# A change to a kernel

A Trainium2 kernel in raw Bass. Each change is traced through the code before it is run; then its result is given, and at the end why.

## The inputs

From the reference program:

~~~python
kernel_name = 'mk_flamingo_gated_d2_seqx_r4_f7f04f'
~~~

The reference program's inputs, by name, type and shape:

~~~text
x: float32 [1, 2048, 256]
ctx_1024: float32 [1, 1601, 256]
mask_BxS2_bf1: bool [1, 1601]
g_xattn: float32 [2]
g_ffn: float32 [2]
L0_xattn_gm: float32 [256]
L0_xattn_bm: float32 [256]
L0_xattn_gl: float32 [256]
L0_xattn_bl: float32 [256]
L0_xattn_Wq: float32 [256, 1024]
L0_xattn_Wk: float32 [256, 1024]
L0_xattn_Wv: float32 [256, 1024]
L0_xattn_Wo: float32 [1024, 256]
L0_ffn_W1: float32 [1024, 256]
L0_ffn_b1: float32 [1024]
L0_ffn_W2: float32 [256, 1024]
L0_ffn_b2: float32 [256]
L0_ffn_scale: float32 []
L1_xattn_Wq: float32 [256, 256]
L1_xattn_bq: float32 [256]
L1_xattn_Wk: float32 [256, 256]
L1_xattn_bk: float32 [256]
L1_xattn_Wv: float32 [256, 256]
L1_xattn_bv: float32 [256]
L1_xattn_Wo: float32 [256, 256]
L1_xattn_bo: float32 [256]
L1_ffn_wqkv: float32 [2, 256, 1536]
L1_ffn_q_scale: float32 [2, 64]
L1_ffn_k_scale: float32 [2, 64]
L1_ffn_wo: float32 [2, 512, 256]
L1_ffn_ln_g: float32 [2, 256]
L1_ffn_ln_b: float32 [2, 256]
L1_ffn_w1: float32 [2, 256, 1364]
L1_ffn_b1: float32 [2, 1364]
L1_ffn_w2: float32 [2, 682, 256]
L1_ffn_b2: float32 [2, 256]
~~~

## The kernel

This version passes the check below. Parts that the changes do not touch are left out, as marked.

~~~python
import numpy as np
import concourse.bass as bass
from concourse import mybir
from contextlib import ExitStack
fp32 = mybir.dt.float32
fp16 = mybir.dt.float16
bf16 = mybir.dt.bfloat16
fp32r = mybir.dt.float32r
int32 = mybir.dt.int32
ALU = mybir.AluOpType
ACT = mybir.ActivationFunctionType
AX = mybir.AxisListType
P = 128
S, D = 2048, 256
CTX = 1601
ST = S // P
CT = -(-CTX // P)
CLAST = CTX - (CT - 1) * P
DK = D // P
EPS = 1e-5
BANK = 512
AH, AD = 16, 64
PAIRS = AH // 2
KT = CT + ST
KEYS = KT * P
LAT0 = CT * P
MASKED = -60000.0
# ... lines 28 to 47 left out
class Memory:
    def __init__(self, nc, ctx):
        self.nc, self.ctx, self.sems, self.free = nc, ctx, {}, []
        self.X = self.sbuf("X", [P, ST, D])
        self.ident = self.sbuf("ident", [P, P])
        self.gate = self.sbuf("gate", [P, 4])
        self.mean = self.sbuf("mean", [P, ST])
        self.rstd = self.sbuf("rstd", [P, ST])
        self.PS = ctx.enter_context(nc.psum_tensor("PS", [P, 8, BANK], fp32))
    def sbuf(self, name, shape, dtype=fp32):
        return self.ctx.enter_context(self.nc.sbuf_tensor(name, shape, dtype))
    def sem(self, name):
        self.sems[name] = self.free.pop() if self.free else self.ctx.enter_context(self.nc.semaphore(name))
        return self.sems[name]
    def give_back(self, prefix, sp):
        ended = [self.sems.pop(name) for name in list(self.sems) if name.startswith(prefix)]
# ... lines 64 to 82 stand in the diff
        sb = lambda n, s, d=fp32: own.enter_context(nc.sbuf_tensor(f"{name}_{n}", s, d))
        stats = sb("stats", [P, T, 6])
        work = sb("work", [P, 8, T])
        mean, rstd = m.mean[:, 0:T], m.rstd[:, 0:T]
        stats_done, step = m.sem(f"{sems}_stats"), m.sem(f"{sems}_step")
        root_wanted, root_done = m.sem(f"{sems}_rootw"), m.sem(f"{sems}_root")
        with nc.Block() as block:
            if loads:
                @block.sync
                def _(sp):
                    loads(sp)
            @block.vector
            def _(dve):
                for t in range(T):
                    nc.vector.bn_stats(stats[:, t, :], src[:, t, :]).then_inc(stats_done, 1)
                dve.wait_ge(stats_done, T)
                me, mo = stats[:, :, 1], stats[:, :, 4]
                qe, qo = stats[:, :, 2], stats[:, :, 5]
                done = [0]
                def chain(ins):
                    done[0] += 1
                    ins.then_inc(step, 1)
                    dve.wait_ge(step, done[0])
# ... lines 106 to 129 left out
            def _(act):
                nc.scalar.preload_act_table(ACT.Sqrt)
                for i in range(2 if twice else 1):
                    act.wait_ge(root_wanted, i + 1)
                    nc.scalar.activation(work[:, 7, :], work[:, 6, :], ACT.Sqrt).then_inc(root_done, 1)
def layernorm_transposed(nc, m, name, src, dst, dst0, groups, affine=None, twice=False, sems=None, loads=None):
    token_statistics(nc, m, name, src, groups * 4, twice, sems, loads)
    sems = sems or name
    with ExitStack() as own:
        staged = [own.enter_context(nc.sbuf_tensor(f"{name}_staged{i}", [P, 4, D], fp32)) for i in range(2)]
        normed, transposed, moved = m.sem(f"{sems}_normed"), m.sem(f"{sems}_tr"), m.sem(f"{sems}_mv")
        with nc.Block() as block:
            @block.vector
            def _(dve):
                for g in range(groups):
                    if g >= 2:
                        dve.wait_ge(transposed, g - 1)
                    for j in range(4):
                        t = g * 4 + j
                        last = nc.vector.tensor_scalar(staged[g % 2][:, j, :], src[:, t, :], m.mean[:, t:t + 1],
                                                       m.rstd[:, t:t + 1], ALU.subtract, ALU.mult)
                    last.then_inc(normed, 1)
            @block.scalar
            def _(act):
                for g in range(groups):
                    act.wait_ge(transposed, g + 1)
                    for k in range(DK):
                        out = dst[:, k, g * BANK + dst0:(g + 1) * BANK + dst0]
                        bank = m.PS[:, 2 * g + k, :]
                        if affine is None:
                            ins = nc.scalar.activation(out, bank, ACT.Copy)
                        else:
                            ins = nc.scalar.activation(out, bank, ACT.Identity, scale=affine[0][:, k:k + 1],
                                                       bias=affine[1][:, k:k + 1])
                    ins.then_inc(moved, 1)
            @block.tensor
            def _(pe):
                for g in range(groups):
                    pe.wait_ge(normed, g + 1)
                    for k in range(DK):
                        for j in range(4):
                            last = nc.tensor.transpose(m.PS[:, 2 * g + k, j * P:(j + 1) * P],
                                                       staged[g % 2][:, j, k * P:(k + 1) * P], m.ident[:])
                    last.then_inc(transposed, 1)
def score_maxima_dve(nc, m, dve, spans, partial, negated, at, row, scored, reduced, base_s, base_r):
    with dve.Fori(0, ST) as t:
        for s, (c0, n) in enumerate(spans):
# ... lines 177 to 182 left out
            nc.vector.tensor_reduce(out, m.PS[:, -(-n // BANK) - 1, 0:w], AX.X, ALU.max).then_inc(reduced, 1)
    dve.wait_ge(reduced, base_r + ST * len(spans))
    nc.vector.tensor_reduce(negated[:], partial[:].rearrange("p s a t -> p t (s a)"), AX.X, ALU.max,
                            negate=True).then_inc(reduced, 1)
    dve.wait_ge(scored, base_s + (ST * len(spans) + 1))
# ... lines 188 to 238 stand in the diff
        probs = [sb(f"probs{i}", [P, 2 * BANK]) for i in range(4)]
        prob_sums = [sb(f"prob_sums{i}", [P, 2 * BANK]) for i in range(2)]
        ones = sb("ones", [P, AD])
        wqkv = [sb(f"w{n}", [P, DK, P]) for n in "qkv"]
        wo = sb("wo", [P, D])
        heads_outT = sb("heads_outT", [P, S])
        inverse, half = sb("inverse", [P, BANK]), sb("half", [P, BANK])
        squares = [[sb(f"squares{j}{i}", [P, BANK], bf16) for i in range(4)] for j in range(2)]
        head_ones = sb("head_ones", [P, 32], bf16)
        peaks, top, bound = sb("peaks", [P, 3]), sb("top", [1, 3]), sb("bound", [1, 1])
# ... lines 249 to 263 stand in the diff
        STEPS = CHUNKS * KT
        MIXES = ST // 2
        SCALE = AD ** -0.5
# ... lines 267 to 278 stand in the diff
            if n == EARLY_AT and i == 0:
                return EARLY
            return UNIT_AT.get(n, ()) if i + 1 < PAIRS else ()
        def units_before(n):
            return len(EARLY) + sum(len(units) for at, units in UNIT_AT.items() if at < n)
# ... lines 284 to 289 left out
        projected, split_hi, unit_free = (m.sem(f"a_{n}") for n in ("projected", "hi", "unit_free"))
        scored, exped, applied, summed = (m.sem(f"a_{n}") for n in ("scored", "exped", "applied", "summed"))
        totalled, inverted, block_out = (m.sem(f"a_{n}") for n in ("totalled", "inverted", "block_out"))
        held = m.sem("a_held")
        halved, heads_done = m.sem("a_halved"), m.sem("a_heads_done")
        mixed, added = (m.sem(f"a_{n}") for n in ("mixed", "added"))
        squared, normed, peaked, peaks_turned, topped, bounded = (
            m.sem(f"a_{n}") for n in ("squared", "normed", "peaked", "peaks_turned", "topped", "bounded"))
# ... lines 298 to 303 stand in the diff
        with nc.Block() as block:
# ... lines 305 to 321 stand in the diff
                    if u == 0:
                        pe.wait_ge(w_loaded, (i + 1) * 48)
                    if u < NORMS:
                        c0, n = kcols[u] if u < NKU else (LAT0 + (u - NKU) * BANK, BANK)
                        w = wqkv[1] if u < NKU else wqkv[0]
# ... lines 327 to 336 left out
                    last.then_inc(projected, 1)
                def norm(i, g, e):
# ... lines 339 to 347 left out
                def turn_peaks(i):
                    pe.wait_ge(peaked, (i + 1) * 3)
                    for c in range(3):
                        last = nc.tensor.matmul(m.PS[0:1, TOTAL, c * P:(c + 1) * P], peaks[:, c:c + 1], m.ident[:],
                                                start=True, stop=True)
                    last.then_inc(peaks_turned, 1)
# ... lines 354 to 421 left out
                def steps(i, e, first, last_pair, guarded):
                    score(i, 0, e, guarded)
                    score(i, 1, e, guarded)
                    for n in range(STEPS):
# ... lines 426 to 454 left out
                        if n in TOTAL_AT:
                            if not last_pair:
                                pe.wait_ge(unit_free, (i + 1) * UNITS + units_before(n))
                                pe.wait_ge(peaked, (i + 1) * 3 + norms_before(n))
                                if n > TURN_AT:
                                    pe.wait_ge(bounded, i + 2)
                            pe.wait_ge(added, i * MIXES)
                            total(i, TOTAL_AT[n])
                    if i + 2 < PAIRS:
                        pe.wait_ge(unit_free, (i + 2) * UNITS)
                        for u, bank in zip(EARLY, (UNIT, TOTAL)):
                            project(i + 2, u, bank)
                def pair(i, e, first, last_pair):
                    bits = pe.value_load(bound[0:1, 0:1].bitcast(int32))
                    pe.wait_ge(unit_free, (i + 1) * UNITS)
                    with pe.If(bits > SAFE_BITS):
                        maxima(i, e)
                        steps(i, e, first, last_pair, True)
                    with pe.Else():
# ... lines 474 to 491 stand in the diff
                    if u >= 4:
                        pe.wait_ge(added, (PAIRS - 1) * MIXES + (u - 3))
# ... lines 494 to 502 stand in the diff
                    else:
                        c0 = (u - NKU) * BANK
                        nc.scalar.activation(Q_hi[e][:, c0:c0 + BANK], m.PS[:, bank, :], ACT.Copy,
                                             scale=SCALE).then_inc(split_hi, 1)
                def square(i, u, e):
                    act.wait_ge(split_hi, i * NORMS + (u + 1))
                    g = u // 4
                    if i * 3 + g > 1:
                        act.wait_ge(normed, i * 3 + g - 1)
                    c0, n = kcols[u] if u < NKU else ((u - NKU) * BANK, BANK)
                    hi = K_hi[e] if u < NKU else Q_hi[e]
                    nc.scalar.activation(squares[(3 * e + g) % 2][u % 4][:, 0:n], hi[:, c0:c0 + n], ACT.Square).then_inc(squared, 1)
                def take_half(i, c):
                    act.wait_ge(applied, i * STEPS + (c + 1) * KT)
                    act.wait_ge(block_out, i * CHUNKS + c)
                    nc.scalar.activation(half[:], m.PS[:, PVB, :], ACT.Copy).then_inc(halved, 1)
                def pair(i, e, first, last_pair):
                    for n in range(STEPS):
# ... lines 521 to 525 left out
                        nc.scalar.activation(probs[n % 4][:], m.PS[:, b0:b0 + 2, :].rearrange("p b c -> p (b c)"),
                                             ACT.Exp).then_inc(exped, 1)
# ... lines 528 to 532 left out
                        if n == 0 and not first and not last_pair:
                            for u in EARLY:
                                square(i + 1, u, 1 - e)
                        for u in units_at(i, n - 4):
                            if u < NORMS:
                                square(i + 1, u, 1 - e)
                    take_half(i, CHUNKS - 1)
# ... lines 540 to 556 stand in the diff
                                                       K_hi[e][:, c0:c0 + n], ALU.subtract)
                    elif u < NORMS:
                        c0 = (u - NKU) * BANK
                        last = nc.vector.scalar_tensor_tensor(
                            out=Q_lo[e][:, c0:c0 + BANK], in0=m.PS[:, bank, :], scalar=SCALE,
# ... lines 562 to 568 left out
                    last.then_inc(unit_free, 1)
                def peak(i, g):
                    dve.wait_ge(normed, i * 3 + (g + 1))
                    nc.vector.tensor_reduce(peaks[:, g:g + 1], m.PS[:, TOTAL, :], AX.X, ALU.max).then_inc(peaked, 1)
                def bound_of(i):
                    dve.wait_ge(peaks_turned, i + 1)
                    nc.vector.tensor_reduce(top[:], m.PS[0:1, TOTAL, 0:3 * P].rearrange("p (c n) -> p c n", n=P),
                                            AX.X, ALU.max).then_inc(topped, 1)
                    dve.wait_ge(topped, i + 1)
                    nc.vector.scalar_tensor_tensor(out=bound[:], in0=top[:, 0:1], scalar=top[:, 1:2],
                                                   in1=top[:, 2:3], op0=ALU.max, op1=ALU.mult).then_inc(bounded, 1)
# ... lines 580 to 593 left out
                def add(i, u, bank):
# ... lines 595 to 611 left out
                def pair(i, e, first, last_pair):
# ... lines 613 to 624 left out
                    for n in range(STEPS):
# ... lines 626 to 628 left out
                        if n in INVERT_AT:
                            c, j = INVERT_AT[n]
                            if c < CHUNKS - 1:
                                if c == 2 and j == 0 and not last_pair:
                                    dve.wait_ge(bounded, i + 2)
# ... lines 634 to 641 left out
                                add(i - 1, u, bank)
                        for u, bank in zip(units_at(i, n - 2), (UNIT, TOTAL)):
                            take_unit(i + 1, u, 1 - e, bank)
                        if n - 2 in NORM_AT and not last_pair:
                            peak(i + 1, NORM_AT[n - 2])
# ... lines 647 to 660 stand in the diff
                for u in range(MIXES):
                    add(PAIRS - 1, u, u % 4)
H = 1024
HT = H // P
def lora_ffn(nc, m, w1_d, b1_d, w2_d, b2_d, scale_d):
    with ExitStack() as own:
        sb = lambda n, s, d=fp32: own.enter_context(nc.sbuf_tensor(f"b_{n}", s, d))
        yT = sb("yT", [P, DK, S])
        W1T, W2T = sb("W1T", [P, DK, H]), sb("W2T", [P, HT, D])
        b1, b2, scale = sb("b1", [P, HT]), sb("b2", [P, 2, D]), sb("scale", [P, 1])
        loaded, first_done, rows_in = m.sem("b_loaded"), m.sem("b_first"), m.sem("b_rows")
        def loads(sp):
            sp.dma_start(W1T[:], w1_d).then_inc(loaded, 16)
            sp.dma_start(W2T[:], w2_d).then_inc(loaded, 16)
            sp.dma_start(b1[:], b1_d).then_inc(loaded, 16)
# ... lines 676 to 683 left out
            def _(sp):
                sp.wait_ge(first_done, 1)
                sp.dma_start(rows[:], first[1:17, :]).then_inc(rows_in, 16)
# ... lines 687 to 728 left out
            def _(pool):
                pool.wait_ge(w_hi, 1)
                for t in range(HT):
                    cols = slice(t * P, (t + 1) * P)
                    take_lo(nc.gpsimd, W1_lo[:, :, cols], W1T[:, :, cols], W1_hi[:, :, cols]).then_inc(w_split, 1)
                pool.wait_ge(w_hi, 2)
                take_lo(nc.gpsimd, W2_lo[:], W2T[:], W2_hi[:]).then_inc(w_split, 1)
# ... lines 736 to 811 left out
        sb = lambda n, s, d=fp32: own.enter_context(nc.sbuf_tensor(f"{name}_{n}", s, d))
# ... lines 813 to 835 left out
            def _(act):
                for g in range(ST // 4):
                    for k in range(DK):
                        act.wait_ge(turned, 2 * g + k + 1)
                        nc.scalar.activation(srcT[:, k, g * BANK:(g + 1) * BANK], m.PS[:, 2 * g + k, :],
                                             ACT.Copy).then_inc(moved, 1)
# ... lines 842 to 852 left out
def narrow_attention(nc, m, ctxT_d, wq_d, wk_d, wv_d, wo_d, bqk_d, bv_d, bo_d, q_parts, k_parts):
    SCALE = CH_D ** -0.5
    with ExitStack() as own:
        sb = lambda n, s, d=fp32: own.enter_context(nc.sbuf_tensor(f"c_{n}", s, d))
# ... lines 857 to 859 left out
        with ExitStack() as inner:
            si = lambda n, s, d=fp32: inner.enter_context(nc.sbuf_tensor(f"c_{n}", s, d))
            V = si("V", [P, CT, CH_HEADS, 32])
            xT = si("xT", [P, DK, S])
            with ExitStack() as proj:
                sp_ = lambda n, s, d=fp32: proj.enter_context(nc.sbuf_tensor(f"c_{n}", s, d))
# ... lines 866 to 881 left out
                projected, acted, split_hi, used = (m.sem(f"c_{n}") for n in ("projected", "acted", "hi", "used"))
# ... lines 883 to 896 left out
                    def _(sp):
                        for qk, n_used in ((1, NU // 2), (0, NU)):
                            sp.wait_ge(used, n_used)
                            parts = k_parts if qk else q_parts
                            sp.dma_start(parts[0], hi[qk][:]).then_inc(kept, 16)
                            sp.dma_start(parts[1], lo[qk][:]).then_inc(kept, 16)
                        sp.wait_ge(kept, 64)
# ... lines 904 to 1155 left out
LH, LD = 8, 64
# ... lines 1157 to 1160 left out
V_RING, K_RING, Z_RING = 6, 4, 3
RAW, W1_PARTS, W2_PARTS = 3, 6, 3
SPLIT_AT = range(2, 2 + W1_PARTS + W2_PARTS)
SCORE_BANK, QK_BANK, V_BANK, OUT_BANK = 3, 0, 2, 7
# ... lines 1165 to 1173 left out
        self.masks, self.wo = sb("masks", [P, 2, 2 * P]), sb("wo", [P, 4, D])
        self.w1_hi, self.w1_lo = sb("w1_hi", [P, DK, 2, GT, P]), sb("w1_lo", [P, DK, 2, GT, P])
        self.w2_hi, self.w2_lo = sb("w2_hi", [P, GT, D]), sb("w2_lo", [P, GT, D])
        self.raw = [sb(f"raw{i}", [P, BANK]) for i in range(RAW)]
        self.b1, self.b2, self.aff = sb("b1", [P, 2, GT]), sb("b2", [P, 2, D]), sb("aff", [P, 2, DK])
# ... lines 1179 to 1190 left out
        raw = wm.raw[part % RAW]
# ... lines 1192 to 1200 left out
        sb = lambda n, sh, d=fp32: own.enter_context(nc.sbuf_tensor(f"{name}_{n}", sh, d))
        wqkv, tables, scales, masks, wo = wm.wqkv, wm.tables, wm.scales, wm.masks, wm.wo
# ... lines 1203 to 1209 left out
        scores, probs = sb("scores", [P, LH, 2 * P]), sb("probs", [P, LH, 2 * P])
# ... lines 1211 to 1220 left out
            def _(sp):
                load_ffn(sp, wm, w, l, s)
# ... lines 1223 to 1360 left out
                def square(w):
                    after(act, "qk_projected", base + w + 1)
                    after(act, "summed", base + w)
                    nc.scalar.activation(squares[:].rearrange("p h d -> p (h d)"),
                                         m.PS[:, QK_BANK:QK_BANK + 2, :].rearrange("p b c -> p (b c)"),
                                         ACT.Square).then_inc(s["squared"], 1)
# ... lines 1367 to 1375 left out
                def root(w):
                    after(act, "summed", base + w + 1)
                    nc.scalar.activation(norms[:, 1, :], norms[:, 0, :], ACT.Sqrt).then_inc(s["rooted"], 1)
# ... lines 1379 to 1530 left out
def shifted_ffn(nc, m, name, Z, shift, wm, tables, after_it, l, s):
    base = l * CH
    with ExitStack() as own:
        sb = lambda n, sh, d=fp32: own.enter_context(nc.sbuf_tensor(f"{name}_{n}", sh, d))
        w1_hi, w1_lo, w2_hi, w2_lo = wm.w1_hi, wm.w1_lo, wm.w2_hi, wm.w2_lo
        b1, b2, aff = wm.b1, wm.b2, wm.aff
        shifted = [sb(f"shifted{i}", [P, 4, D]) for i in range(2)]
        stats, work = sb("stats", [P, 4, 6]), sb("work", [P, 8, 4])
        mean, rstd = sb("mean", [P, 4]), sb("rstd", [P, 4])
# ... lines 1540 to 1548 left out
        with nc.Block() as block:
            @block.sync
            def _(sp):
                if after_it:
                    load_attention(sp, wm, tables, after_it, s)
            @block.gpsimd
            def _(pool):
                def copy_first_half(c):
                    after(pool, "h_turned", base + c - 1)
                    nc.gpsimd.tensor_copy(shifted[c % 2][:, :, 0:P], Z[:, 4 * c:4 * c + 4, 0:P]).then_inc(s["first_half"], 1)
                for c in range(CH):
                    copy_first_half(c)
# ... lines 1561 to 1623 left out
                def root(c):
                    act.wait_ge(s["root_wanted"], base + c + 1)
                    nc.scalar.activation(work[:, 7, :], work[:, 6, :], ACT.Sqrt).then_inc(s["root_done"], 1)
# ... lines 1627 to 1661 left out
            def _(dve):
                steps = [0]
                def chain(ins):
                    steps[0] += 1
                    ins.then_inc(s["step"], 1)
                    dve.wait_ge(s["step"], l * CH * LN_STEPS + steps[0])
# ... lines 1668 to 1685 left out
                def stage(c):
                    dve.wait_ge(s["root_done"], base + c + 1)
                    chain(nc.vector.reciprocal(rstd[:], work[:, 7, :]))
                    for j in range(4):
                        x = shifted[c % 2][:, j, :]
                        last = nc.vector.tensor_scalar(x, x, mean[:, j:j + 1], rstd[:, j:j + 1], ALU.subtract, ALU.mult)
                    last.then_inc(s["staged"], 1)
# ... lines 1693 to 1698 left out
                def gate(c, t):
# ... lines 1700 to 1744 left out
def local_transformer(nc, m, tables, layers, out_d):
    s = {n: m.sem(f"d_{n}") for n in ATTENTION_SIGNALS + FFN_SIGNALS}
    with ExitStack() as own:
        sb = lambda n, sh: own.enter_context(nc.sbuf_tensor(f"d_{n}", sh, fp32))
# ... lines 1749 to 1756 left out
            def _(dve):
                for t in range(ST):
                    nc.vector.tensor_scalar(Z[:, t, :], m.X[:, t, :], m.mean[:, t:t + 1], m.rstd[:, t:t + 1],
                                            ALU.subtract, ALU.mult)
            @block.gpsimd
            def _(pool):
                nc.gpsimd.memset(shift[:], 0.0).then_inc(shift_cleared, 1)
                pool.wait_ge(shift_cleared, 1)
                nc.gpsimd.tensor_copy(shift[:, 0, 1:P], m.ident[:, 0:P - 1])
                nc.gpsimd.tensor_copy(shift[:, 1, 0:1], m.ident[:, P - 1:P])
# ... lines 1767 to 1771 left out
        with nc.Block() as block:
            @block.vector
            def _(dve):
                for c in range(4):
                    x = m.X[:, 4 * c:4 * c + 4, :].rearrange("p t d -> p (t d)")
                    nc.vector.scalar_tensor_tensor(out=x, in0=Z[:, 4 * c:4 * c + 4, :].rearrange("p t d -> p (t d)"),
                                                   scalar=m.gate[:, 3:4], in1=x, op0=ALU.mult,
                                                   op1=ALU.add).then_inc(mixed_in, 1)
            @block.sync
            def _(sp):
                for c in range(4):
                    sp.wait_ge(mixed_in, c + 1)
                    sp.dma_start(out_d[4 * c * P:4 * (c + 1) * P, :].rearrange("(t p) d -> p t d", p=P),
                                 m.X[:, 4 * c:4 * c + 4, :]).then_inc(stored, 16)
                sp.wait_ge(stored, 64)
LAYER_INPUTS = ("wqkv", "scales", "wo", "w1", "b1", "w2", "b2", "aff")
def flamingo_blocks(nc, d):
    q_parts = [nc.dram_tensor(f"q_part{i}", (P, DK, S), fp16, kind="Internal").ap() for i in range(2)]
    k_parts = [nc.dram_tensor(f"k_part{i}", (P, DK, CTX), fp16, kind="Internal").ap() for i in range(2)]
# ... lines 1791 to 1798 stand in the diff
        local_transformer(nc, m, dict(rotary=d["rotary"], masks=d["masks"]), layers, d["out"])
def rotary_tables():
    f = np.float32
    half = np.arange(0, LD, 2, dtype=f)
# ... lines 1803 to 1807 left out
    scale = np.tile((base[None, :] ** power[:, None]).astype(f), 2)
# ... lines 1809 to 1811 left out
def window_masks():
    i, j = np.arange(P)[:, None], np.arange(P)[None, :]
    big = np.float32(-1e30)
    mask = np.zeros((P, 2, 2 * P), np.float32)
# ... lines 1816 to 1819 left out
def lay_out(a):
    rows = lambda w, n: w.reshape(n, P, -1).transpose(1, 0, 2)
    col = lambda v: v.reshape(-1, P).T
    twice = lambda v: np.stack([v, v])
# ... lines 1824 to 1829 stand in the diff
        d[f"l0x_w{n}"] = a[f"L0_xattn_W{n}"].reshape(DK, P, PAIRS, P).transpose(2, 1, 0, 3)
    d["l0x_wo"] = a["L0_xattn_Wo"].reshape(PAIRS, P, D)
    d["l0f_w1"], d["l0f_b1"] = rows(a["L0_ffn_W1"].T, DK), col(a["L0_ffn_b1"])
    d["l0f_w2"], d["l0f_b2"] = rows(a["L0_ffn_W2"].T, HT), twice(a["L0_ffn_b2"])
# ... lines 1834 to 1838 left out
    for l in range(DEPTH):
# ... lines 1840 to 1845 left out
        layer = dict(wqkv=rows(g("wqkv"), DK), scales=np.stack([np.stack(qk_scales), np.stack([swapped(v) for v in qk_scales])]),
                     wo=rows(g("wo"), INNER // P), w1=w1.reshape(DK, P, 2, GT, P).transpose(1, 0, 2, 3, 4),
                     b1=b1.reshape(2, GT, P).transpose(2, 0, 1), w2=rows(w2, GT), b2=twice(g("b2")),
                     aff=np.stack([col(g("ln_g")), col(g("ln_b"))], 1))
# ... lines 1850 to 1862 left out
~~~

## The check

Each version is built for the chip and then run in the instruction-level simulator with its race detector on. The run must end, and the outputs must be finite and agree with the reference within bounds. A version can fail by a data race, a semaphore race, a deadlock, NaN or inf, wrong values, a read of memory that it has not written, or a refusal by the build. The simulator fills memory that was never written with NaN and refuses most reads of bytes that still belong to an earlier tile.

## Change 1, to the kernel above

~~~diff
--- before.py
+++ after.py
@@ -64,19 +64,6 @@
         for sem in ended:
             sp.sem_clear(sem)
         self.free += ended
-def setup(nc, m, x_d, ident_d, gates_d):
-    raw = m.sbuf("gate_raw", [P, 4])
-    loaded, gates_done = m.sem("setup_loaded"), m.sem("gates_done")
-    with nc.Block() as block:
-        @block.sync
-        def _(sp):
-            sp.dma_start(m.X[:], x_d.rearrange("(t p) d -> p t d", p=P)).then_inc(loaded, 16)
-            sp.dma_start(m.ident[:], ident_d).then_inc(loaded, 16)
-            sp.dma_start(raw[:], gates_d.partition_broadcast(P)).then_inc(loaded, 16)
-        @block.scalar
-        def _(act):
-            act.wait_ge(loaded, 48)
-            nc.scalar.activation(m.gate[:], raw[:], ACT.Tanh).then_inc(gates_done, 1)
 def token_statistics(nc, m, name, src, T, twice=False, sems=None, loads=None):
     sems = sems or name
     with ExitStack() as own:
@@ -188,51 +175,15 @@
     for a, r in zip(at, row):
         last = nc.vector.tensor_copy(r, m.PS[a:a + 1, 0:4, :].rearrange("p b c -> p (b c)"))
     last.then_inc(reduced, 1)
-def context_attention(nc, m, ctx_d, mask_d, valid_d, affines_d, wq_d, wk_d, wv_d, wo_d):
+def context_attention(nc, m, x_d, ident_d, gates_d, ctx_d, mask_d, valid_d, aux_k_d, aux_q_d, affines_d, wq_d, wk_d, wv_d, wo_d):
     with ExitStack() as own:
         sb = lambda n, s, d=fp32: own.enter_context(nc.sbuf_tensor(f"a_{n}", s, d))
         kvT = sb("kvT", [P, DK, KEYS])
         aff = sb("aff", [P, 4, DK])
         valid = sb("valid", [P, KT])
         aux_k, aux_q = sb("aux_k", [P, KEYS], fp16), sb("aux_q", [P, S], fp16)
-        with nc.sbuf_tensor("a_ctx", [P, 16, D], fp32) as ctx_tok:
-            with ExitStack() as masks:
-                mask_f = masks.enter_context(nc.sbuf_tensor("a_mask", [P, LAT0], mybir.dt.uint8))
-                valid_f = masks.enter_context(nc.sbuf_tensor("a_valid_in", [P, CT], mybir.dt.uint8))
-                loaded, cleared, bias_done = m.sem("a_loaded"), m.sem("a_cleared"), m.sem("a_bias_done")
-                with nc.Block() as block:
-                    @block.gpsimd
-                    def _(pool):
-                        nc.gpsimd.memset(ctx_tok[:, CT - 1:16, :], 0.0).then_inc(cleared, 1)
-                    @block.sync
-                    def _(sp):
-                        sp.dma_start(ctx_tok[:, 0:CT - 1, :],
-                                     ctx_d[0:(CT - 1) * P, :].rearrange("(t p) d -> p t d", p=P)).then_inc(loaded, 16)
-                        sp.dma_start(aff[:], affines_d).then_inc(loaded, 16)
-                        sp.dma_start(valid_f[:], valid_d).then_inc(loaded, 16)
-                        sp.wait_ge(cleared, 2)
-                        sp.dma_start(ctx_tok[0:CLAST, CT - 1, :], ctx_d[(CT - 1) * P:CTX, :]).then_inc(loaded, 16)
-                        sp.dma_start(mask_f[32:33, 0:CTX], mask_d).then_inc(loaded, 16)
-                        sp.dma_start(mask_f[96:97, 0:CTX], mask_d).then_inc(loaded, 16)
-                        sp.wait_ge(loaded, 96)
-                    @block.vector
-                    def _(dve):
-                        nc.vector.memset(mask_f[:], 0).then_inc(cleared, 1)
-                        nc.vector.memset(valid[:, CT:KT], 1.0)
-                        nc.vector.memset(aux_k[:], 0.0)
-                        nc.vector.memset(aux_q[:], 0.0).then_inc(bias_done, 1)
-                        dve.wait_ge(bias_done, 1)
-                        for h in range(2):
-                            nc.vector.memset(aux_k[64 * h:64 * h + 1, :], 1.0)
-                            nc.vector.memset(aux_q[64 * h + 32:64 * h + 33, :], 1.0)
-                        dve.wait_ge(loaded, 96)
-                        nc.vector.tensor_copy(valid[:, 0:CT], valid_f[:])
-                        for h in range(2):
-                            row = slice(64 * h + 32, 64 * h + 33)
-                            nc.vector.tensor_scalar(aux_k[row, 0:LAT0], mask_f[row, :], -MASKED, MASKED,
-                                                    ALU.mult, ALU.add)
-            layernorm_transposed(nc, m, "a_ctx", ctx_tok, kvT, 0, 4, (aff[:, 0, :], aff[:, 1, :]))
-        layernorm_transposed(nc, m, "a_lat", m.X, kvT, LAT0, 4, (aff[:, 2, :], aff[:, 3, :]), twice=True)
+        gate_raw = sb("gate_raw", [P, 4])
+        mask_in, valid_in = sb("mask", [P, CTX], mybir.dt.uint8), sb("valid_in", [P, CT], mybir.dt.uint8)
         K_hi, K_lo = ([sb(f"K_{part}{e}", [P, KEYS], fp16) for e in range(2)] for part in ("hi", "lo"))
         Q_hi, Q_lo = ([sb(f"Q_{part}{e}", [P, S], fp16) for e in range(2)] for part in ("hi", "lo"))
         V = [sb(f"V{e}", [P, KT, P]) for e in range(2)]
@@ -249,15 +200,11 @@
         passed = sb("passed", [1, 2])
         spans = [(0, 4 * BANK), (4 * BANK, KEYS - 4 * BANK)]
         partial, negated = sb("partial", [P, len(spans), 2, ST]), sb("negated", [P, ST])
-        ones_cleared = m.sem("a_ones_cleared")
-        with nc.Block() as block:
-            @block.gpsimd
-            def _(pool):
-                nc.gpsimd.memset(ones[:], 1.0)
-                nc.gpsimd.memset(head_ones[:], 0.0).then_inc(ones_cleared, 1)
-                pool.wait_ge(ones_cleared, 1)
-                for h in range(2):
-                    nc.gpsimd.memset(head_ones[64 * h:64 * h + 64, h:h + 1], 1.0)
+        stats = [sb(f"stats{i}", [P, n, 6]) for i, n in enumerate((CT, ST))]
+        work = [sb(f"work{i}", [P, 8, n]) for i, n in enumerate((CT, ST))]
+        means = [(sb("ctx_mean", [P, CT]), sb("ctx_rstd", [P, CT])), (m.mean, m.rstd)]
+        ctx_tile = lambda t: probs[t // 4][:, t % 4 * D:(t % 4 + 1) * D]
+        staged = prob_sums
         NKU, NQU, NVU = -(-KEYS // BANK), S // BANK, -(-KT // 4)
         UNITS, NORMS = NKU + NQU + NVU, NKU + NQU
         CHUNKS = S // BANK
@@ -267,12 +214,12 @@
         PVB, TOTAL, UNIT = 4, 6, 7
         PARTS = 4
         MIX_AT = {12: (0, 1), 15: (2, 3), 18: (4, 5), 21: (6, 7)}
-        UNIT_AT = {35: (2, 3), 41: (4,), 46: (5, 6), 51: (7, 8), 64: (9,), 69: (10, 11), 75: (12,), 79: (13,),
-                   92: (14, 15), 97: (16, 17), 102: (18, 19)}
+        UNIT_AT = {28: (2, 3), 39: (4,), 44: (5, 6), 57: (7, 8), 67: (9,), 72: (10, 11), 78: (12,), 82: (13,),
+                   86: (14, 15), 95: (16, 17), 100: (18, 19)}
         EARLY, EARLY_AT = (0, 1), 12
-        NORM_AT = {41: 0, 64: 1, 75: 2}
-        TURN_AT = 79
-        LATE_TOTAL_AT, TOTAL_AT = 3, {30: 0, 59: 1, 88: 2}
+        NORM_AT = {39: 0, 67: 1, 78: 2}
+        TURN_AT = 82
+        LATE_TOTAL_AT, TOTAL_AT = 3, {33: 0, 62: 1, 91: 2}
         INVERT_AT = {n + 1 + j: (c, j) for n, c in TOTAL_AT.items() for j in range(PARTS + 1)}
         INVERT_AT.update({LATE_TOTAL_AT + 1 + j: (CHUNKS - 1, j) for j in range(PARTS + 1)})
         def units_at(i, n):
@@ -298,6 +245,24 @@
         max_scored, max_reduced, max_cleared = (m.sem(f"a_{n}") for n in ("max_scored", "max_reduced", "max_cleared"))
         MAX_SCORED, MAX_REDUCED = ST * len(spans) + 1, ST * len(spans) + 2
         kcols = [(u * BANK, min(BANK, KEYS - u * BANK)) for u in range(NKU)]
+        ident_in, gate_in, small_in, masks_in, aux_in = (m.sem(f"a_{n}") for n in ("ident_in", "gate_in", "small_in", "masks_in", "aux_in"))
+        ctx_in, x_in = [m.sem(f"a_ctx_in{i}") for i in range(4)], [m.sem(f"a_x_in{i}") for i in range(2)]
+        tail_cleared, ones_done, gate_done, aux_done = (m.sem(f"a_{n}") for n in ("tail_cleared", "ones_done", "gate_done", "aux_done"))
+        stats_done, ln_step, root_wanted, root_done = (m.sem(f"a_{n}") for n in ("stats", "ln_step", "root_wanted", "root_done"))
+        ln_staged, ln_turned, ln_moved = (m.sem(f"a_{n}") for n in ("ln_staged", "ln_turned", "ln_moved"))
+        GROUPS = [(0, range(4 * g, min(4 * g + 4, CT)), 4 * g * P) for g in range(-(-CT // 4))]
+        CTX_GROUPS = len(GROUPS)
+        GROUPS += [(1, range(4 * g, 4 * g + 4), LAT0 + 4 * g * P) for g in range(ST // 4)]
+        LN_BANK = 4
+        FIRST = [0, 1, 2, 12, 13, 14, 3, 4, 5, 6, 7, 8, 9, 10, 11, 15, 16, 17, 18, 19]
+        def groups_for(u):
+            if u < NKU:
+                end = kcols[u][0] + kcols[u][1]
+            elif u < NORMS:
+                end = LAT0 + (u - NKU + 1) * BANK
+            else:
+                end = min(KEYS, (u - NORMS + 1) * BANK)
+            return -(-end // BANK) if end <= LAT0 else CTX_GROUPS + -(-(end - LAT0) // BANK)
         def pairs(engine, pair):
             for i in range(PAIRS):
                 pair(i, i % 2, i == 0, i == PAIRS - 1)
@@ -305,17 +270,42 @@
             @block.sync
             def _(sp):
                 def load_w(i):
-                    sp.wait_ge(projected, i * UNITS)
+                    if not isinstance(i, int):
+                        sp.wait_ge(projected, i * UNITS)
                     for w, w_d in zip(wqkv, (wq_d, wk_d, wv_d)):
                         sp.dma_start(w[:], w_d[ds(i, 1)].rearrange("o p k n -> p (o k) n")).then_inc(w_loaded, 16)
                 def load_wo(i):
                     sp.wait_ge(mixed, i * MIXES)
                     sp.dma_start(wo[:], wo_d[ds(i, 1)].rearrange("o p n -> p (o n)")).then_inc(wo_loaded, 16)
+                sp.dma_start(m.ident[:], ident_d).then_inc(ident_in, 16)
+                for g in range(CTX_GROUPS - 1):
+                    sp.dma_start(probs[g][:].rearrange("p (t d) -> p t d", d=D),
+                                 ctx_d[4 * g * P:4 * (g + 1) * P, :].rearrange("(t p) d -> p t d", p=P)).then_inc(ctx_in[g], 16)
+                sp.wait_ge(tail_cleared, 1)
+                sp.dma_start(ctx_tile(CT - 1)[0:CLAST, :], ctx_d[(CT - 1) * P:CTX, :]).then_inc(ctx_in[3], 16)
+                for i in range(2):
+                    sp.dma_start(m.X[:, 8 * i:8 * i + 8, :],
+                                 x_d[8 * i * P:8 * (i + 1) * P, :].rearrange("(t p) d -> p t d", p=P)).then_inc(x_in[i], 16)
+                sp.dma_start(aff[:], affines_d).then_inc(small_in, 16)
+                sp.dma_start(valid_in[:], valid_d).then_inc(small_in, 16)
                 load_w(0)
+                sp.dma_start(gate_raw[:], gates_d.partition_broadcast(P)).then_inc(gate_in, 16)
+                sp.dma_start(mask_in[32:33, :], mask_d).then_inc(masks_in, 16)
+                sp.dma_start(mask_in[96:97, :], mask_d).then_inc(masks_in, 16)
+                sp.dma_start(aux_k[:], aux_k_d).then_inc(aux_in, 16)
+                sp.dma_start(aux_q[:], aux_q_d).then_inc(aux_in, 16)
                 with sp.Fori(0, PAIRS - 1) as i:
                     load_w(i + 1)
                     load_wo(i)
                 load_wo(PAIRS - 1)
+            @block.gpsimd
+            def _(pool):
+                nc.gpsimd.memset(ctx_tile(CT - 1), 0.0).then_inc(tail_cleared, 1)
+                nc.gpsimd.memset(ones[:], 1.0)
+                nc.gpsimd.memset(head_ones[:], 0.0).then_inc(ones_done, 1)
+                pool.wait_ge(ones_done, 1)
+                for h in range(2):
+                    nc.gpsimd.memset(head_ones[64 * h:64 * h + 64, h:h + 1], 1.0).then_inc(ones_done, 1)
             @block.tensor
             def _(pe):
                 def project(i, u, bank):
@@ -474,18 +464,50 @@
                         nc.tensor.matmul(m.PS[0:1, 0, 0:1], peaks[:, 0:1], m.ident[:, 0:1], start=True,
                                          stop=True).then_inc(max_scored, 2 * MAX_SCORED)
                         steps(i, e, first, last_pair, False)
-                for u in range(UNITS):
-                    if u >= 4:
-                        pe.wait_ge(unit_free, u - 3)
-                    if u == UNITS - 1:
-                        pe.wait_ge(bounded, 1)
-                    project(0, u, u % 4)
-                    if u % 4 == 1 and 4 < u < 16:
-                        if u > 5:
-                            pe.wait_ge(peaked, u // 4 - 1)
-                        norm(0, u // 4 - 1, 0)
-                    if u == UNITS - 3:
-                        turn_peaks(0)
+                def turn_group(G):
+                    pe.wait_ge(ln_staged, G + 1)
+                    if G >= 2:
+                        pe.wait_ge(ln_moved, G - 1)
+                    for k in range(DK):
+                        for j in range(len(GROUPS[G][1])):
+                            last = nc.tensor.transpose(m.PS[:, LN_BANK + 2 * (G % 2) + k, j * P:(j + 1) * P],
+                                                       staged[G % 2][:, j * D + k * P:j * D + (k + 1) * P], m.ident[:])
+                    last.then_inc(ln_turned, 1)
+                def first_units(units):
+                    for u in units:
+                        at = FIRST.index(u)
+                        pe.wait_ge(ln_moved, groups_for(u))
+                        if at >= 4:
+                            pe.wait_ge(unit_free, at - 3)
+                        project(0, u, at % 4)
+                def first_norm(g):
+                    pe.wait_ge(ln_moved, len(GROUPS))
+                    if g:
+                        pe.wait_ge(peaked, g)
+                    norm(0, g, 0)
+                pe.wait_ge(ident_in, 16)
+                pe.wait_ge(ones_done, 3)
+                turn_group(0)
+                turn_group(1)
+                first_units([0])
+                turn_group(2)
+                first_units([1])
+                turn_group(3)
+                first_units([2, 12, 13, 14])
+                for g in range(4):
+                    turn_group(CTX_GROUPS + g)
+                    first_units([3 + g])
+                first_units([7])
+                first_norm(0)
+                first_units([8, 9])
+                first_norm(1)
+                first_units([10, 11, 15])
+                first_norm(2)
+                first_units([16])
+                turn_peaks(0)
+                first_units([17, 18, 19])
+                pe.wait_ge(bounded, 1)
+                pe.wait_ge(aux_done, 2)
                 pairs(pe, pair)
                 total(PAIRS - 1, CHUNKS - 1)
                 for u in range(MIXES):
@@ -494,9 +516,23 @@
                     mix(PAIRS - 1, u, u % 4)
             @block.scalar
             def _(act):
-                nc.scalar.preload_act_table(ACT.Exp)
-                def take_unit(i, u, e, bank):
-                    act.wait_ge(projected, i * UNITS + (u + 1))
+                def move_group(G):
+                    act.wait_ge(ln_turned, G + 1)
+                    kind, tiles, c0 = GROUPS[G]
+                    n = len(tiles) * P
+                    for k in range(DK):
+                        last = nc.scalar.activation(kvT[:, k, c0:c0 + n], m.PS[:, LN_BANK + 2 * (G % 2) + k, 0:n], ACT.Identity,
+                                                    scale=aff[:, 2 * kind, k:k + 1], bias=aff[:, 2 * kind + 1, k:k + 1])
+                    last.then_inc(ln_moved, 1)
+                def root(n, kind):
+                    act.wait_ge(root_wanted, n)
+                    nc.scalar.activation(work[kind][:, 7, :], work[kind][:, 6, :], ACT.Sqrt).then_inc(root_done, 1)
+                def take_first(units):
+                    for u in units:
+                        take_unit(0, u, 0, FIRST.index(u) % 4, FIRST.index(u))
+                        square(0, u, 0)
+                def take_unit(i, u, e, bank, at=None):
+                    act.wait_ge(projected, i * UNITS + ((u if at is None else at) + 1))
                     if u < NKU:
                         c0, n = kcols[u]
                         nc.scalar.activation(K_hi[e][:, c0:c0 + n], m.PS[:, bank, 0:n], ACT.Copy).then_inc(split_hi, 1)
@@ -540,17 +576,91 @@
                     if i + 2 < PAIRS:
                         for u, bank in zip(EARLY, (UNIT, TOTAL)):
                             take_unit(i + 2, u, e, bank)
-                for u in range(NORMS):
-                    take_unit(0, u, 0, u % 4)
-                    square(0, u, 0)
+                nc.scalar.preload_act_table(ACT.Sqrt)
+                root(1, 0)
+                act.wait_ge(small_in, 32)
+                move_group(0)
+                move_group(1)
+                take_first([0])
+                move_group(2)
+                take_first([1])
+                move_group(3)
+                root(2, 1)
+                root(3, 1)
+                take_first([2])
+                for g in range(4):
+                    move_group(CTX_GROUPS + g)
+                    take_first([3 + g])
+                take_first([7, 8, 9, 10, 11])
+                act.wait_ge(gate_in, 16)
+                nc.scalar.activation(m.gate[:], gate_raw[:], ACT.Tanh).then_inc(gate_done, 1)
+                nc.scalar.preload_act_table(ACT.Exp)
                 pairs(act, pair)
             @block.vector
             def _(dve):
-                def take_unit(i, u, e, bank):
+                steps = [0]
+                def chain(ins):
+                    steps[0] += 1
+                    ins.then_inc(ln_step, 1)
+                    dve.wait_ge(ln_step, steps[0])
+                def statistics(kind, tiles):
+                    for t in tiles:
+                        x = m.X[:, t, :] if kind else ctx_tile(t)
+                        nc.vector.bn_stats(stats[kind][:, t, :], x).then_inc(stats_done, 1)
+                def variance(kind):
+                    dve.wait_ge(stats_done, CT + (ST if kind else 4))
+                    w, st = work[kind], stats[kind]
+                    me, mo, qe, qo = st[:, :, 1], st[:, :, 4], st[:, :, 2], st[:, :, 5]
+                    nc.vector.tensor_tensor(w[:, 0, :], me, mo, ALU.add)
+                    nc.vector.tensor_tensor(w[:, 1, :], me, mo, ALU.subtract)
+                    nc.vector.tensor_tensor(w[:, 2, :], qe, qo, ALU.add)
+                    chain(nc.vector.memset(w[:, 3, :], EPS))
+                    nc.vector.tensor_scalar(means[kind][0][:], w[:, 0, :], 0.5, None, ALU.mult)
+                    nc.vector.scalar_tensor_tensor(out=w[:, 4, :], in0=w[:, 1, :], scalar=0.25, in1=w[:, 1, :],
+                                                   op0=ALU.mult, op1=ALU.mult)
+                    chain(nc.vector.scalar_tensor_tensor(out=w[:, 5, :], in0=w[:, 2, :], scalar=1.0 / D, in1=w[:, 3, :],
+                                                         op0=ALU.mult, op1=ALU.add))
+                    nc.vector.tensor_tensor(w[:, 6, :], w[:, 4, :], w[:, 5, :], ALU.add).then_inc(root_wanted, 1)
+                def invert_root(kind, n):
+                    dve.wait_ge(root_done, n)
+                    chain(nc.vector.reciprocal(means[kind][1][:], work[kind][:, 7, :]))
+                def second_norm():
+                    w, rstd = work[1], m.rstd[:]
+                    chain(nc.vector.tensor_scalar(w[:, 0, :], w[:, 2, :], 1.0 / D, None, ALU.mult))
+                    nc.vector.tensor_tensor(w[:, 5, :], w[:, 0, :], w[:, 4, :], ALU.add)
+                    chain(nc.vector.tensor_tensor(w[:, 1, :], rstd, rstd, ALU.mult))
+                    chain(nc.vector.tensor_tensor(w[:, 2, :], w[:, 5, :], w[:, 1, :], ALU.mult))
+                    nc.vector.tensor_scalar(w[:, 6, :], w[:, 2, :], EPS, None, ALU.add).then_inc(root_wanted, 1)
+                def invert_second():
+                    w, rstd = work[1], m.rstd[:]
+                    dve.wait_ge(root_done, 3)
+                    chain(nc.vector.reciprocal(w[:, 0, :], w[:, 7, :]))
+                    chain(nc.vector.tensor_tensor(rstd, rstd, w[:, 0, :], ALU.mult))
+                def stage(G):
+                    if G >= 2:
+                        dve.wait_ge(ln_turned, G - 1)
+                    kind, tiles, _ = GROUPS[G]
+                    mean, rstd = means[kind]
+                    for j, t in enumerate(tiles):
+                        x = m.X[:, t, :] if kind else ctx_tile(t)
+                        last = nc.vector.tensor_scalar(staged[G % 2][:, j * D:(j + 1) * D], x, mean[:, t:t + 1], rstd[:, t:t + 1],
+                                                       ALU.subtract, ALU.mult)
+                    last.then_inc(ln_staged, 1)
+                def take_first(units):
+                    for u in units:
+                        take_unit(0, u, 0, FIRST.index(u) % 4, FIRST.index(u))
+                def mask_keys():
+                    dve.wait_ge(aux_in, 32)
+                    dve.wait_ge(masks_in, 32)
+                    for h in range(2):
+                        row = slice(64 * h + 32, 64 * h + 33)
+                        nc.vector.tensor_scalar(aux_k[row, 0:CTX], mask_in[row, :], -MASKED, MASKED,
+                                                ALU.mult, ALU.add).then_inc(aux_done, 1)
+                def take_unit(i, u, e, bank, at=None):
                     if u < NORMS:
                         dve.wait_ge(split_hi, i * NORMS + (u + 1))
                     else:
-                        dve.wait_ge(projected, i * UNITS + (u + 1))
+                        dve.wait_ge(projected, i * UNITS + ((u if at is None else at) + 1))
                     if u < NKU:
                         c0, n = kcols[u]
                         last = nc.vector.tensor_tensor(K_lo[e][:, c0:c0 + n], m.PS[:, bank, 0:n],
@@ -647,14 +757,49 @@
                         if n - 2 == TURN_AT and not last_pair:
                             bound_of(i + 1)
                     take_heads(i, CHUNKS - 1)
-                for u in range(UNITS):
-                    if u == UNITS - 1:
-                        dve.wait_ge(bounded, 1)
-                    take_unit(0, u, 0, u % 4)
-                    if u % 4 == 1 and 4 < u < 16:
-                        peak(0, u // 4 - 1)
-                    if u == UNITS - 3:
-                        bound_of(0)
+                nc.vector.memset(valid[:, CT:KT], 1.0)
+                for g in range(CTX_GROUPS):
+                    dve.wait_ge(ctx_in[g], 16)
+                    statistics(0, GROUPS[g][1])
+                dve.wait_ge(x_in[0], 16)
+                statistics(1, range(0, 4))
+                variance(0)
+                statistics(1, range(4, 8))
+                invert_root(0, 1)
+                stage(0)
+                stage(1)
+                dve.wait_ge(x_in[1], 16)
+                statistics(1, range(8, 12))
+                stage(2)
+                statistics(1, range(12, 16))
+                stage(3)
+                variance(1)
+                dve.wait_ge(small_in, 32)
+                nc.vector.tensor_copy(valid[:, 0:CT], valid_in[:])
+                invert_root(1, 2)
+                second_norm()
+                take_first([0])
+                invert_second()
+                stage(4)
+                take_first([1])
+                stage(5)
+                take_first([2])
+                stage(6)
+                take_first([12])
+                stage(7)
+                take_first([13, 14, 3, 4, 5])
+                mask_keys()
+                take_first([6, 7])
+                peak(0, 0)
+                take_first([8, 9])
+                peak(0, 1)
+                take_first([10, 11, 15])
+                peak(0, 2)
+                take_first([16])
+                bound_of(0)
+                take_first([17, 18, 19])
+                dve.wait_ge(gate_done, 1)
+                dve.wait_ge(bounded, 1)
                 pairs(dve, pair)
                 for j in range(PARTS + 1):
                     invert(PAIRS - 1, CHUNKS - 1, j)
@@ -1791,8 +1936,8 @@
     layers = [{n: d[f"l1f_{n}{l}"] for n in LAYER_INPUTS} for l in range(DEPTH)]
     with ExitStack() as ctx:
         m = Memory(nc, ctx)
-        setup(nc, m, d["x"], d["ident"], d["gates"])
-        context_attention(nc, m, d["ctx"], d["mask"], d["valid"], d["l0x_aff"], d["l0x_wq"], d["l0x_wk"], d["l0x_wv"], d["l0x_wo"])
+        context_attention(nc, m, d["x"], d["ident"], d["gates"], d["ctx"], d["mask"], d["valid"], d["aux_k"], d["aux_q"],
+                          d["l0x_aff"], d["l0x_wq"], d["l0x_wk"], d["l0x_wv"], d["l0x_wo"])
         lora_ffn(nc, m, d["l0f_w1"], d["l0f_b1"], d["l0f_w2"], d["l0f_b2"], d["l0f_scale"])
         narrow_attention(nc, m, d["ctxT"], d["l1x_wq"], d["l1x_wk"], d["l1x_wv"], d["l1x_wo"],
                          d["l1x_bqk"], d["l1x_bv"], d["l1x_bo"], q_parts, k_parts)
@@ -1824,6 +1969,10 @@
     d = dict(x=a["x"][0], ident=np.eye(P, dtype=np.float32), gates=np.concatenate([a["g_xattn"], a["g_ffn"]]),
              ctx=a["ctx_1024"][0], mask=a["mask_BxS2_bf1"].view(np.uint8), ctxT=rows(a["ctx_1024"][0].T, DK),
              rotary=rotary_tables(), masks=window_masks())
+    aux_k, aux_q = np.zeros((P, KEYS), np.float16), np.zeros((P, S), np.float16)
+    aux_k[[0, 64], :], aux_q[[32, 96], :] = 1, 1
+    aux_k[[32, 96], CTX:LAT0] = MASKED
+    d["aux_k"], d["aux_q"] = aux_k, aux_q
     d["valid"] = np.pad(d["mask"], ((0, 0), (0, LAT0 - CTX))).reshape(CT, P).T
     d["l0x_aff"] = np.stack([col(a[f"L0_xattn_{n}"]) for n in ("gm", "bm", "gl", "bl")], 1)
     for n in "qkv":
~~~

### Trace

1. The hunks in order.
 - `setup` goes; its loads of `m.X`, `m.ident` and the gates need new homes.
 - `context_attention` loses `ctx_tok`, the mask block and both layernorm calls; gains `gate_raw`, `mask_in`, `valid_in`.
 - The `ones` block goes; `stats`, `work`, `means`, `ctx_tile` (on `probs`) and `staged = prob_sums` arrive.
 - `UNIT_AT`, `NORM_AT`, `TURN_AT`, `TOTAL_AT` are retimed.
 - New semaphores, `GROUPS`, `LN_BANK = 4`, `FIRST`, `groups_for`.
 - Sync and GpSimd bodies: loads and memsets.
 - PE, ACT and DVE preludes interleave layernorm groups with pair 0's units.
 - The call and host tables `aux_k`, `aux_q`.

2. Constants: `CT` 13, `CLAST` 65, `KT` 29, `KEYS` 3712, `LAT0` 1664, `NKU` 8, `NQU` 4, `NVU` 8, `UNITS` 20, `NORMS` 12. `GROUPS` has 4 + 4 entries; group 3 holds tile 12 only, at columns 1536 to 1663. `ctx_tile(12)` is `probs[3][:, 0:256]`. Each index fits.

3. Is there SBUF room? Per partition, with `m.X` and `ident`: kvT 29696, aux 11520, K 29696, Q 16384, V 29696, probs 16384, sums 8192, heads 8192, squares 8192, `inverse`/`half` 4096, weights 4096, X 16384; the rest, about 1601 of mask included, adds some 5 KB. That is near 188 KB against about 208 KiB.

4. Who writes each loaded byte before its reader? `ident`: `pe.wait_ge(ident_in, 16)`. Context: one semaphore per group. The tail: GpSimd zeros all 128 rows, `sp.wait_ge(tail_cleared, 1)`, then 65 rows land; rows 65 on stay zero. X: `x_in[0]` before tiles 0 to 7, `x_in[1]` before 8 to 15. `aff` and `valid_in`: both waits are for the full 32. Since every wait on a shared DMA semaphore takes its whole total, no partial fill can satisfy one, which is the hazard the Trainium skill's DMA page describes for shared counts.

5. `ones` and `head_ones`: one increment after the zeroing, two after the halves, and PE waits 3. The unsignalled `ones` memset precedes the signalled ones in the same Pool queue, over the same partitions per core, so each core has written it first.

6. Statistics. `variance(0)` waits 13 + 4 = 17, exactly the `bn_stats` issued by then; `variance(1)` waits 29, after X tiles 4 to 15. In `variance`, the three sums precede a chained memset, and `w[:, 4, :]` precedes the chained `w[:, 5, :]`; the waits cover them. `second_norm` forms var·rstd² + EPS, then `invert_second` multiplies rstd by the new reciprocal. Row 6 is rewritten only after `root_done` 2, and row 7 only after the chained reciprocal read it. Values hold.

7. Layernorm ring. `stage(G)` waits `ln_turned >= G-1`, so group G-2 has left `staged`. `turn_group(G)` waits `ln_moved >= G-1`, so banks 4,5 or 6,7 are drained. For G=2 both values are 1; for G=7 both are 6. `move_group(3)` copies 128 columns only. Affine rows 0,1 and 2,3 match the old calls.

8. Unit order. `FIRST` puts units 12, 13, 14 at positions 3, 4, 5. PE projects 0,1,2,12,13,14,3,...,7,8,9,10,11,15,...,19; DVE takes in that same order, so `unit_free >= at-3` names the bank's last user. ACT splits 0 to 11 in plain order, so `split_hi >= u+1` is right, and `projected` uses `at+1`. `groups_for`: unit 2 gives 3; unit 3 ends at 2048 and gives 5; unit 6 ends at 3584 and gives 8; Q unit 8 gives 5. All match the columns read.

9. Can it deadlock? DVE stages 0 to 3; `stage(3)` needs turn 1, which PE does first. ACT moves 0 to 3 around units 0 and 1, then root 2; DVE answers with `second_norm`, root 3 follows. DVE takes 0 from `split_hi` 1, already posted. PE's unit 14 needs `unit_free` 2: DVE takes 1 after `stage(4)`, which needs turn 2. `stage(6)` needs turn 4: PE has `ln_staged` 5. Unit 3 needs free 3, given before `stage(6)`. Unit 4 needs free 4, given by 12, before `stage(7)`; `stage(7)` needs turn 5, ahead of unit 4 on PE. Units 5 and 6 need 13 and 14, after `stage(7)`. No cycle.

10. Norms: ACT's square for unit 8 (g=2) waits `normed >= 1`; PE issues norm 0 after unit 7, ahead of unit 8. Norms 1 and 2 wait `peaked` 1 and 2, which DVE posts after units 9's and 7's takes in order. `turn_peaks` follows unit 16, and DVE's `bound_of` follows its take of 16. `first_norm` waits all eight moves, so bank 6 is out of layernorm use.

11. Reused buffers: could Exp overwrite a context tile still being staged? ACT passed `ln_turned` 4, which PE posts after `ln_staged` 4. Likewise any `prob_sums` writer that follows `exped` is behind `ln_turned` 8. `wqkv` reload waits `projected` 20.

12. Mask table: host rows 0, 64 of `aux_k` and 32, 96 of `aux_q` are ones, `CTX:LAT0` is MASKED; `mask_keys` fills 0 to 1600 after both DMA totals, and PE waits `aux_done` 2. -60000 is a multiple of 32, exact in fp16. Gate: ACT writes after `gate_in`, DVE waits `gate_done`.

13. Retimed pairs. Bank `TOTAL` use by step, from 28 to 91: units 28, total 33, inverts 34 to 37, norm 39, units 44, units 57, total 62, inverts 63 to 66, norm 67, units 72, norm 78, turn 82, units (14, 15) at 86, total 91. A new neighbour is unit 15 in `TOTAL` four steps after `turn_peaks`, while DVE reads the bank in `bound_of` at its step 84. Before, a total at 88, with `pe.wait_ge(bounded, i + 2)` under `if n > TURN_AT`, came between. The wait in front of the unit projections is in the left-out lines of `steps`/`project`, so this ordering cannot be settled here; waiting for unit 13 alone would not cover it, because `take_unit` precedes `bound_of`. Norm 67 meets the last invert step as 64 did.

14. Weighing: the prelude's counts, banks and data flow close. No printed line shows a fault. The riskiest access is unit 15's projection into `TOTAL` at 86, a possible PSUM race if nothing unseen waits on `bounded`; among the new printed accesses, the context tiles in `probs` are closed by `ln_staged` through `ln_turned`. The forecast is a pass, with a data race as the main alternative.

Verdict before the run: it passes the check (chance of passing: 62 in 100).

### Result

The version passed the check. It also gave the right result on a Trainium2 chip.

## Why change 1 passed

A near version failed with a data race:

~~~text
RaceCondition: Single-core race (core 0)
WRITE(a_kvT) without proper synchronization with prior op READ(a_kvT) which is PE instruction #65, but this WRITE is only synchronized with PE instructions through #64.
Prior Instruction I-194 :  PE Matmult wait:S[a_unit_free]>=3 out=[dt.float32@PS_set+1024:[[4096, 128], [1, 512]]] in=[dt.float32@a_kvT_set+1536:[[7424, 128], [1, 512]], dt.float32@a_wk_set:[[256, 128], [1, 128]]] start_tensor_calc=True stop_tensor_calc=False tile_size=(128, 128) tile_position=(0, 0) 
[cut]
~~~

From that version to this one:

~~~diff
--- before.py
+++ after.py
@@ -263,5 +263,5 @@
             else:
                 end = min(KEYS, (u - NORMS + 1) * BANK)
-            return -(-end // BANK) if end <= LAT0 else CTX_GROUPS - -(-(end - LAT0) // BANK)
+            return -(-end // BANK) if end <= LAT0 else CTX_GROUPS + -(-(end - LAT0) // BANK)
         def pairs(engine, pair):
             for i in range(PAIRS):
~~~

The easiest place to break was the overlap of layernorm groups with pair 0's projections on `kvT`. ACT fills it group by group in `move_group`, while PE already reads it in `first_units`. The guard is `pe.wait_ge(ln_moved, groups_for(u))`, and its number must cover every column of the unit.

Unit 3 reads columns 1536 to 2047. Groups 3 (1536 to 1663) and 4 (1664 to 2175) write them, so five moves are needed. In this version `groups_for(3)` is 4 + 1 = 5.

In the near version the sign gives 4 - 1 = 3. The Matmult in the message fits unit 3: it reads `a_kvT` at 1536, writes bank 2 (offset 1024, position 6 mod 4) and waits `unit_free` 3. PE issues it straight after `turn_group(4)`. The write is not named. It is likely `move_group(4)`, ordered only behind `ln_turned` 5, that is, behind the last transpose of that group; this fits "through #64". Nothing then ordered the write against read #65.

The rule comes from the message and the code: where one engine reads, in the same Block, bytes that another engine must write first, the read needs a wait that covers the last writer. The passing run, in the simulator and on the chip, agrees with the plus sign.

The trace in hindsight. The forecast was right. Step 8 decided it: it computed "unit 3 ends at 2048 and gives 5", the value the near version lacked, though step 14 named other accesses as the riskiest.

Step 5 is false in "over the same partitions per core": the halves cover 64 partitions, and the second starts at 64. Only the zeroing has the same split; `pool.wait_ge(ones_done, 1)` on it is enough.

Step 10 is false in "after units 9's and 7's takes in order": `peaked` 1 follows unit 7's take and 2 follows unit 9's.

Step 13 left unit 15 in `TOTAL` beside `bound_of` open, because the guarding lines are left out. The run reports no race there; which unseen line orders it stays unknown.

To carry over. When a producer's groups are interleaved with consumers of the same buffer, compute the wait count for a unit that straddles the boundary between two kinds of group, and compare it with the last group that writes its columns.
